# A change to a kernel

A Trainium2 kernel in raw Bass. Each change is traced through the code before it is run; then its result is given, and at the end why.

## The inputs

The reference program's inputs, by name, type and shape:

~~~text
L0_attn_a_x: float32 [16, 256, 128]
L0_attn_a_Wq: float32 [128, 128]
L0_attn_a_bq: float32 [128]
L0_attn_a_Wk: float32 [128, 128]
L0_attn_a_bk: float32 [128]
L0_attn_a_Wv: float32 [128, 128]
L0_attn_a_bv: float32 [128]
L0_attn_a_Wo: float32 [128, 128]
L0_attn_a_bo: float32 [128]
L0_attn_a_rw: float32 [16, 8, 64]
L0_attn_b_Wq: float32 [128, 128]
L0_attn_b_bq: float32 [128]
L0_attn_b_Wk: float32 [128, 128]
L0_attn_b_bk: float32 [128]
L0_attn_b_Wv: float32 [128, 128]
L0_attn_b_bv: float32 [128]
L0_attn_b_Wo: float32 [128, 128]
L0_attn_b_bo: float32 [128]
L0_ffn_wqkv: float32 [2, 128, 1536]
L0_ffn_q_scale: float32 [2, 64]
L0_ffn_k_scale: float32 [2, 64]
L0_ffn_wo: float32 [2, 512, 128]
L0_ffn_ln_g: float32 [2, 128]
L0_ffn_ln_b: float32 [2, 128]
L0_ffn_w1: float32 [2, 128, 682]
L0_ffn_b1: float32 [2, 682]
L0_ffn_w2: float32 [2, 341, 128]
L0_ffn_b2: float32 [2, 128]
~~~

## The kernel

This version passes the check below. Parts that the changes do not touch are left out, as marked.

~~~python
from contextlib import ExitStack, contextmanager
import numpy as np
import concourse.bass as bass
from concourse import mybir
F32 = mybir.dt.float32
F32R = mybir.dt.float32r
BF16 = mybir.dt.bfloat16
ACT = mybir.ActivationFunctionType
ALU = mybir.AluOpType
AX = mybir.AxisListType
P = 128
SEQS, SEQ, DIM = 16, 256, 128
TOK = SEQS * SEQ
PAIR = 2 * SEQ
PAIRS = TOK // PAIR
DEPTH = 2
HEADS, DH, WINDOW = 8, 64, 64
INNER = HEADS * DH
CHUNKS = INNER // P
HID = int(DIM * 4 * 2 / 3)
# ... lines 21 to 28 stand in the diff
    freq = 1.0 / 10000.0 ** (half / DH)
    t = np.arange(SEQ, dtype=np.float64)
    ang = t[:, None] * freq[None]
    base = (half + 0.4 * DH) / (1.4 * DH)
    scale = base[None] ** ((t - SEQ // 2) / (WINDOW // 2))[:, None]
    two = lambda a: np.concatenate([a, a], 1)
    cos, sin, scale = two(np.cos(ang)), two(np.sin(ang)), two(scale)
    sign = np.where(np.arange(DH) < DH // 2, -1.0, 1.0)[None]
    qk_scale = 8.0
    tabs = np.stack([cos * scale * qk_scale, sign * sin * scale * qk_scale, cos / scale, sign * sin / scale], 1)
    return np.ascontiguousarray(tabs.reshape(2, P, 4, DH).transpose(1, 0, 2, 3)).astype(np.float32)
def window_masks():
    i = np.arange(P)[:, None]
    j = np.arange(P)[None]
    m0 = i - j
    m1 = WINDOW + i % WINDOW - j
    return np.concatenate([np.where((d >= 0) & (d <= WINDOW), 0.0, MASKED) for d in (m0, m1)], 1)
def constants():
    return {
        "c_rot": rotary_tables(),
        "c_mask": window_masks().astype(np.float32),
        "c_ident": np.eye(P, dtype=np.float32),
        "c_cent": (np.eye(P) - 1.0 / DIM).astype(np.float32),
        "c_hm": (np.arange(P)[:, None] // A_F == np.arange(16)[None] // A_DK).astype(np.float32),
        "c_mean": np.full((P, P), 1.0 / DIM, np.float32),
        "c_sel": np.stack([np.arange(P)[:, None] // 16 + 8 * h == np.arange(P)[None] // 8 for h in range(2)], 1).astype(np.float32),
        "c_dm": (np.arange(P)[:, None] % 16 == np.arange(16)[None]).astype(np.float32),
    }
def load_block(nc, K):
    with nc.Block() as block:
        @block.sync
        def _(sp):
            sp.dma_start(K.ident[:], K.d["c_ident"]).then_inc(K.s.const_in, 16)
            sp.dma_start(K.tok[:], K.d["L0_attn_a_x"].rearrange("b (u p) c -> p (b u) c", p=P)).then_inc(K.s.x_in, 16)
            sp.dma_start(K.rot[:], K.d["c_rot"]).then_inc(K.s.const_in, 16)
            sp.dma_start(K.rsum[:, 0, 0, 0:2 * P], K.d["c_mask"]).then_inc(K.s.const_in, 16)
            sp.dma_start(K.mean_w[:], K.d["c_mean"]).then_inc(K.s.const_in, 16)
            sp.dma_start(K.cent_w[:], K.d["c_cent"]).then_inc(K.s.const_in, 16)
            sp.wait_ge(K.s.const_in, 16 * 5)
        @block.gpsimd
        def _(pool):
# ... lines 70 to 77 stand in the diff
            pe.wait_ge(K.s.x_in, 16)
            for j in range(PAIRS):
                if j >= 2:
                    pe.wait_ge(K.s.xt_out, j - 1)
                for q in range(4):
                    mm = pe.transpose(K.proj[j % 2][:, q * P:(q + 1) * P], K.tok[:, 4 * j + q, :], K.ident[:])
                mm.then_inc(K.s.xt_done, 1)
        @block.vector
        def _(dve):
            dve.wait_ge(K.s.const_in, 16 * 5)
            dve.tensor_copy(K.mask[:], K.rsum[:, 0, 0, 0:2 * P])
            dve.tensor_copy(K.identb[:], K.ident[:])
            for j in range(PAIRS):
                dve.wait_ge(K.s.xt_done, j + 1)
                dve.tensor_copy(K.X[:, j * PAIR:(j + 1) * PAIR], K.proj[j % 2][:]).then_inc(K.s.xt_out, 1)
def store_block(nc, K):
    with nc.Block() as block:
        @block.vector
        def _(dve):
            for j in range(PAIRS):
                sl = slice(j * PAIR, (j + 1) * PAIR)
                dve.tensor_tensor(K.X[:, sl], K.X[:, sl], K.Y[:, sl], ALU.add).then_inc(K.s.fin_sum, 1)
            for j in range(PAIRS):
                dve.wait_ge(K.s.fin_t, j + 1)
                dve.tensor_copy(K.tok[:, 4 * j:4 * j + 4, :], K.proj[j % 2][:].rearrange("p (q c) -> p q c", c=P)).then_inc(K.s.fin_out, 1)
        @block.tensor
        def _(pe):
            for j in range(PAIRS):
                pe.wait_ge(K.s.fin_sum, j + 1)
                if j >= 2:
                    pe.wait_ge(K.s.fin_out, j - 1)
                for q in range(4):
                    t0 = j * PAIR + q * P
                    mm = pe.transpose(K.proj[j % 2][:, q * P:(q + 1) * P], K.X[:, t0:t0 + P], K.ident[:])
                mm.then_inc(K.s.fin_t, 1)
        @block.sync
        def _(sp):
            out = K.out.rearrange("b (u p) c -> p (b u) c", p=P)
            for j in range(PAIRS):
                sp.wait_ge(K.s.fin_out, j + 1)
                sp.dma_start(out[:, 4 * j:4 * j + 4, :], K.tok[:, 4 * j:4 * j + 4, :]).then_inc(K.s.stored, 16)
            sp.wait_ge(K.s.stored, 16 * PAIRS)
def norm_block(nc, K, n, add_y=False, shift=False, affine=False, split=False):
    S = K.s
    HALF_RUN = PAIRS // 2
    src = K.Y if shift else K.X
    if shift:
        with nc.Block() as block:
            @block.gpsimd
            def _(pool):
                pool.memset(K.lns[:], 0.0)
    with nc.Block() as block:
        @block.gpsimd
        def _(pool):
            with pool.Fori(0, HALF_RUN) as i:
                g = n * HALF_RUN + i
                for b in range(2):
                    t0 = (i * 2 + b) * PAIR
                    if shift:
                        if b == 0:
                            pool.wait_ge(S.ln_cent, 1 + 2 * g)
                        pool.tensor_copy(K.lns[0:64, b], src[0:64, bass.ds(t0, PAIR)])
# ... lines 140 to 142 left out
                    elif add_y:
                        if b == 0:
                            pool.wait_ge(S.ln_cent, 1 + 2 * g)
                        pool.tensor_tensor(K.lns[:, b], K.X[:, bass.ds(t0, PAIR)], K.Y[:, bass.ds(t0, PAIR)], ALU.add).then_inc(S.ln_src, 1)
                    else:
                        if b == 0:
                            pool.wait_ge(S.ln_cent, 1 + 2 * g)
                        pool.tensor_copy(K.lns[:, b], K.X[:, bass.ds(t0, PAIR)]).then_inc(S.ln_src, 1)
# ... lines 151 to 162 left out
        def _(act):
            act.preload_act_table_set("natural_log_exp_and_others")
            with act.Fori(0, HALF_RUN) as i:
# ... lines 166 to 169 left out
                for b in range(2):
                    act.wait_ge(S.ln_var, 2 * g + b + 1)
                    act.activation(K.lnl[:, b], K.sc[b][:], ACT.Ln, bias=K.eps[:]).then_inc(S.ln_log, 1)
                    act.wait_ge(S.ln_log, 2 * g + b + 1)
                    act.activation(K.lnr[:, b], K.lnl[:, b], ACT.Exp, scale=-0.5).then_inc(S.ln_rstd, 1)
        @block.vector
        def _(dve):
            with dve.Fori(0, HALF_RUN) as i:
                g = n * HALF_RUN + i
                for b in range(2):
                    t0 = (i * 2 + b) * PAIR
                    dve.wait_ge(S.ln_mean, 2 * g + b + 1)
                    if add_y:
                        dve.tensor_copy(K.X[:, bass.ds(t0, PAIR)], K.lns[:, b])
                    dve.wait_ge(S.ln_nrm, 1 + 2 * g)
                    dve.tensor_tensor(K.lnd[:, b], K.lns[:, b], K.proj[b][:], ALU.subtract).then_inc(S.ln_cent, 1)
                for b in range(2):
# ... lines 187 to 191 left out
                    if affine:
                        dve.wait_ge(S.ln_nrm, 1 + 2 * g + b + 1)
                        dve.tensor_scalar(K.lng[:, b], K.lnf[:, b], K.colp[:, 0:1], K.colp[:, 1:2], ALU.mult, ALU.add).then_inc(S.ln_aff, 1)
# ... lines 195 to 206 left out
def weights_block(nc, K, l, n):
    S = K.s
# ... lines 209 to 211 left out
    with nc.Block() as block:
# ... lines 213 to 237 left out
        def _(dve):
# ... lines 239 to 242 left out
            dve.tensor_tensor(K.tab[:], K.rot[:], K.cols[:].unsqueeze(1).broadcast_to([P, 2, 4, DH]), ALU.mult)
# ... lines 244 to 248 left out
TILES = 4 * PAIRS
LEAD = 5
FIRST, LAST = -LEAD - 1, TILES + 2
def attention_block(nc, K, n):
    S = K.s
    pt = K.pt
    tokens = lambda t: slice(t * P, (t + 1) * P)
    heads = lambda x: x.rearrange("p (h d) -> p h d", d=DH)
    halves = lambda x: x.rearrange("p (h a d) -> p h a d", a=2, d=DH // 2)
    blocks = lambda x: x.rearrange("p (k j) -> p k j", j=P)
    slot = lambda t: 3 * (t // 2) + 2 * (t % 2)
    with nc.Block() as block:
# ... lines 261 to 283 left out
        def _(pe):
# ... lines 285 to 303 left out
            def scores(i):
# ... lines 305 to 309 left out
                for e in range(2):
                    if i >= 1:
                        pe.wait_ge(S.f_ex, 2 * TILES * n + 2 * (i - 1) + e + 1)
                    pe.matmul(K.sc[e][:].rearrange("p (s k) -> p s k", s=2), K.identb[:],
                              K.mask[:].unsqueeze(1).broadcast_to([P, 2, 2 * P]), start=True, stop=False)
                for s in range(2):
                    for w in (1, 0, 3, 2):
# ... lines 317 to 320 left out
                        for e in range(2):
                            r = slice(e * DH, (e + 1) * DH)
# ... lines 323 to 333 left out
            def attend(i):
# ... lines 335 to 339 left out
                pe.wait_ge(S.f_p1, TILES * n + i + 1)
                pe.wait_ge(S.f_ve, TILES * n + min(i + 5, TILES))
                if i + 5 > TILES:
                    pe.wait_ge(S.f_ot, TILES * n + i)
                for s in range(2):
                    for k, (q0, q1) in enumerate(((0, P), (P, P + 64), (P + 64, SEQ))):
                        for e in range(2):
                            hc = slice((2 * c + e) * DH, (2 * c + e + 1) * DH)
                            blk = 2 * s + min(k, 1)
                            q = slice(0, P) if k == 0 else slice((k - 1) * 64, k * 64)
                            mm = pe.matmul(K.ob[e * DH:(e + 1) * DH, s * SEQ + q0:s * SEQ + q1],
                                           K.v[:, b, 3 * s + k, hc], K.ptb[:, r, e, blk, q], start=True, stop=True)
                mm.then_inc(S.f_pv, 1)
            def turn_tile(i, j, w):
                pe.wait_ge(S.f_scl, 2 * TILES * n + 2 * j + (2, 1)[w])
                if i >= 1:
                    pe.wait_ge((S.f_p0, S.f_p1)[w], TILES * n + i)
                elif j >= 1:
                    pe.wait_ge((S.f_tq, S.f_tk)[w], TILES * n + j)
                for c in range(CHUNKS):
                    mm = pe.transpose(pt[w][:, tokens(c)], K.sm[:, j % 2, w, tokens(c)], K.ident[:])
                mm.then_inc((S.f_ttq, S.f_ttk)[w], 1)
            def project(i):
                p, c = divmod(i, 4)
                pe.wait_ge(S.f_ot, TILES * n + i + 1)
                if c == 0 and p >= 1:
                    pe.wait_ge(S.f_y, PAIRS * n + p)
                pe.matmul(K.ss[:], K.wo[:, c], K.ot[:, c], start=(c == 0), stop=(c == CHUNKS - 1)).then_inc(S.f_wo, 1)
            for i in range(FIRST, LAST):
                if 0 <= i + LEAD < TILES:
                    query_key(i + LEAD)
                if 0 <= i < TILES:
                    scores(i)
                if 0 <= i + 3 < TILES:
                    values(i + 3, i)
                if 1 <= i <= TILES:
                    turn_probabilities(i - 1)
                if 2 <= i:
                    project(i - 2)
                if 0 <= i + LEAD - 1 < TILES:
                    turn_tile(i, i + LEAD - 1, 1)
                if 1 <= i <= TILES:
                    attend(i - 1)
                if 0 <= i + LEAD - 1 < TILES:
                    turn_tile(i, i + LEAD - 1, 0)
        @block.vector
        def _(dve):
            def times_cos(j, w):
                t, r = j % 4, j % 2
                if j >= 2:
                    dve.wait_ge(S.f_sum, 2 * TILES * n + 2 * (j - 2) + w + 1)
                dve.wait_ge(S.f_sq, 2 * TILES * n + 2 * j + w + 1)
                return dve.tensor_tensor(heads(K.m1[:, r, w]), heads(K.proj[w][:]),
                                         K.tab[:, t % 2, 2 * w].unsqueeze(1).broadcast_to([P, HEADS, DH]), ALU.mult)
            def times_sin(j, w):
                t, r = j % 4, j % 2
                if j >= 2:
                    dve.wait_ge(S.f_sum, 2 * TILES * n + 2 * (j - 2) + w + 1)
                dve.wait_ge(S.f_sq, 2 * TILES * n + 2 * j + w + 1)
                return dve.tensor_tensor(halves(K.m2[:, r, w]), halves(K.proj[w][:])[:, :, ::-1],
                                         K.tab[:, t % 2, 2 * w + 1].rearrange("p (a d) -> p a d", a=2).unsqueeze(1).broadcast_to(
# ... lines 401 to 411 stand in the diff
                    dve.tensor_reduce(K.nmax[:, e], blocks(K.sc[e][:]), AX.X, ALU.max, negate=True).then_inc(S.f_mx, 1)
            def keep_probabilities(i):
                dve.wait_ge(S.f_pt, 2 * TILES * n + 2 * i + 1)
                if i >= 2:
                    dve.wait_ge(S.f_pv, TILES * n + i - 1)
                dve.tensor_copy(K.ptb[:, i % 2, 0], blocks(pt[0][:])).then_inc(S.f_p0, 1)
            def inverses(i):
                dve.wait_ge(S.f_ex, 2 * TILES * n + 2 * i + 2)
                dve.reciprocal(K.rden[:, i % 2], K.den[:, i % 2]).then_inc(S.f_rd, 1)
            def keep_keys(j):
                q, t = divmod(j, 4)
                dve.wait_ge(S.f_ttk, TILES * n + j + 1)
                if q >= 2 and t == 0:
                    dve.wait_ge(S.f_sc, 2 * TILES * n + 8 * (q - 1))
                dve.tensor_copy(K.kT[:, q % 2, :, tokens(t)], blocks(pt[1][:])).then_inc(S.f_tk, 1)
            def residual(p):
                sl = slice(p * PAIR, (p + 1) * PAIR)
                dve.wait_ge(S.f_wo, TILES * n + 4 * (p + 1))
                dve.tensor_tensor(K.Y[:, sl], K.ss[:], K.Y[:, sl], ALU.add).then_inc(S.f_y, 1)
            def high_parts(q):
                dve.wait_ge((S.f_h0, S.f_h1)[q % 2], 16 * PAIRS * n + 32 * (q // 2 + 1))
                if q >= 2:
                    dve.wait_ge(S.f_v, TILES * n + 4 * (q - 1))
                dve.tensor_copy(K.hhi[:, q % 2], K.hs[:, q % 2]).then_inc(S.f_hi, 1)
            for i in range(FIRST, LAST):
                j = i + LEAD
                if 0 <= j < TILES:
                    times_sin(j, 0)
                if 0 <= i < TILES:
                    maxima(i)
                if 1 <= i <= TILES:
                    keep_probabilities(i - 1)
                if 0 <= j < TILES:
                    times_cos(j, 0).then_inc(S.f_m, 1)
                    times_cos(j, 1)
                    times_sin(j, 1).then_inc(S.f_m, 1)
                    norms(j)
                if 0 <= i < TILES:
                    inverses(i)
                if 0 <= j - 1 < TILES:
                    keep_keys(j - 1)
                if i % 4 == 1 and i >= 5:
                    residual((i - 5) // 4)
                if i % 4 == 2 and 0 <= (i + LEAD + 1) // 4 < PAIRS:
                    high_parts((i + LEAD + 1) // 4)
        @block.scalar
        def _(act):
            act.preload_act_table_set("natural_log_exp_and_others")
            def squares(j):
                for w in range(2):
                    act.wait_ge(S.f_q, 2 * TILES * n + 2 * j + w + 1)
                    if w == 0 and j >= 1:
                        act.wait_ge(S.f_ss, TILES * n + j)
                    act.activation(K.sq[:, w], K.proj[w][:], ACT.Square).then_inc(S.f_sq, 1)
            def exponentials(i):
                r = i % 2
                for e in range(2):
                    act.wait_ge(S.f_mx, 2 * TILES * n + 2 * i + e + 1)
                    if e == 0 and i >= 2:
                        act.wait_ge(S.f_pt, 2 * TILES * n + 2 * (i - 1))
                    for k in range(4):
                        ins = act.activation(K.prob[:, r, e, k], K.sc[e][:, tokens(k)], ACT.Exp,
                                             bias=K.nmax[:, e, k:k + 1], accum_out=K.den[:, r, e, k:k + 1])
                    ins.then_inc(S.f_ex, 1)
            def keep_probabilities(i):
                act.wait_ge(S.f_pt, 2 * TILES * n + 2 * i + 2)
                if i >= 2:
                    act.wait_ge(S.f_pv, TILES * n + i - 1)
                act.copy(K.ptb[:, i % 2, 1], blocks(pt[1][:])).then_inc(S.f_p1, 1)
            def keep_output(i):
                act.wait_ge(S.f_pv, TILES * n + i + 1)
                if i >= 4:
                    act.wait_ge(S.f_wo, TILES * n + i - 3)
                act.copy(K.ot[:, i % 4], K.ob[:]).then_inc(S.f_ot, 1)
            def keep_values(m):
                q, t = divmod(m, 4)
                act.wait_ge(S.f_v, TILES * n + m + 1)
# ... lines 489 to 501 stand in the diff
                if q >= 2 and t == 0:
                    act.wait_ge(S.f_sc, 2 * TILES * n + 8 * (q - 1))
                act.copy(K.qT[:, q % 2, :, tokens(t)], blocks(pt[0][:])).then_inc(S.f_tq, 1)
            for i in range(FIRST, LAST):
                j = i + LEAD
                if 0 <= j < TILES:
                    squares(j)
                if 0 <= i + 3 < TILES:
                    keep_values(i + 3)
                if 1 <= i <= TILES:
                    keep_probabilities(i - 1)
                if 0 <= i < TILES:
                    exponentials(i)
                if 1 <= i <= TILES:
# ... lines 516 to 523 stand in the diff
                r = i % 2
                for e in range(2):
                    pool.wait_ge(S.f_rd, TILES * n + i + 1)
                    pool.tensor_tensor(K.prob[:, r, e], K.prob[:, r, e], K.rden[:, r, e].unsqueeze(2).broadcast_to([P, 4, P]),
                                       ALU.mult).then_inc(S.f_pn, 1)
            def sums(j):
                r = j % 2
                for w in range(2):
                    pool.wait_ge(S.f_m, 2 * TILES * n + 2 * j + w + 1)
# ... lines 533 to 538 stand in the diff
                    pool.wait_ge(S.f_sum, 2 * TILES * n + 2 * j + w + 1)
                    pool.wait_ge(S.f_rn, TILES * n + j + 1)
                    pool.tensor_tensor(heads(K.sm[:, r, w]), heads(K.sm[:, r, w]),
                                       K.rnt[:, r, w * HEADS:(w + 1) * HEADS].unsqueeze(2).broadcast_to([P, HEADS, DH]),
                                       ALU.mult).then_inc(S.f_scl, 1)
            def low_parts(q):
                pool.wait_ge(S.f_hi, PAIRS * n + q + 1)
                pool.tensor_tensor(K.hlo[:, q % 2], K.hs[:, q % 2], K.hhi[:, q % 2].bitcast(F32), ALU.subtract).then_inc(S.f_lo, 1)
            for i in range(FIRST, LAST):
                j = i + LEAD
# ... lines 549 to 554 stand in the diff
                if i % 4 == 2 and 0 <= (i + LEAD + 1) // 4 < PAIRS:
                    low_parts((i + LEAD + 1) // 4)
SHIFTS = ((0, 1), (1, 2), (2, 4), (4, 6), (6, 8))
def mlp_block(nc, K, n):
    S = K.s
    NM = len(HID_CHUNKS)
    UPS = NM * PAIRS
    cent = (K.pt[0], K.pt[1], K.sc[0], K.sc[1])
    var = (K.ss, K.ob)
    pair = lambda p: slice(p * PAIR, (p + 1) * PAIR)
    with nc.Block() as block:
        @block.sync
        def _(sp):
            for k, (p0, p1) in enumerate(SHIFTS):
                c0, c1 = p0 * PAIR, p1 * PAIR
                sp.dma_start(K.shifted[0:64, c0:c1], K.Y[0:64, c0:c1]).then_inc(S.g_h[k], 16)
                sp.dma_start(K.shifted[64:128, c0:c1].rearrange("p (s t) -> p s t", t=SEQ)[:, :, 1:SEQ],
                             K.Y[64:128, c0:c1].rearrange("p (s t) -> p s t", t=SEQ)[:, :, 0:SEQ - 1]).then_inc(S.g_h[k], 16)
        @block.gpsimd
        def _(pool):
            pool.memset(K.shifted[64:128].rearrange("p (s t) -> p s t", t=SEQ)[:, :, 0:1], 0.0).then_inc(S.g_z, 1)
        @block.tensor
        def _(pe):
            def centre(p):
                for k, (p0, p1) in enumerate(SHIFTS):
                    if p == p0:
                        pe.wait_ge(S.g_h[k], 32 * n + 32)
                if p == 0:
                    pe.wait_ge(S.g_z, n + 1)
                if p >= 4:
                    pe.wait_ge(S.g_t, PAIRS * n + p - 3)
                pe.matmul(cent[p % 4][:], K.cent_w[:], K.shifted[:, pair(p)], start=True, stop=True).then_inc(S.g_ct, 1)
            def variance(p):
                pe.wait_ge(S.g_sq, PAIRS * n + p + 1)
                if p >= 2:
                    pe.wait_ge(S.g_ln, PAIRS * n + p - 1)
                pe.matmul(var[p % 2][:], K.mean_w[:], K.lnq[:, p % 2], start=True, stop=True).then_inc(S.g_var, 1)
            def up(x):
                p, m = divmod(x, NM)
                h0, hn = HID_CHUNKS[m]
                b = p % 2
                if m == 0:
                    pe.wait_ge(S.g_lo, PAIRS * n + p + 1)
                for side in (1, 0):
                    bank = (K.proj if side else K.sc)[x % 2]
                    if x >= 2:
                        pe.wait_ge(S.gl if side else S.u, UPS * n + x - 1)
                    elif side == 0:
                        pe.wait_ge(S.g_t, PAIRS * n + PAIRS)
                    lo = side * HID + h0
                    pe.matmul(bank[0:hn, :], K.w1_hi[:, lo:lo + hn], K.hhi[:, b], start=True, stop=False)
                    pe.matmul(bank[0:hn, :], K.w1_hi[:, lo:lo + hn], K.hlo[:, b], start=False, stop=False)
                    pe.matmul(bank[0:hn, :], K.w1_lo[:, lo:lo + hn], K.hhi[:, b], start=False, stop=True).then_inc(S.up, 1)
            def down(x):
                p, m = divmod(x, NM)
                hn = HID_CHUNKS[m][1]
                pe.wait_ge(S.u, UPS * n + x + 1)
                if m == 0:
                    if p >= 1:
                        pe.wait_ge(S.ff_y, PAIRS * n + p)
                    else:
                        pe.wait_ge(S.g_ln, PAIRS * n + PAIRS)
# ... lines 617 to 629 left out
        def _(act):
# ... lines 631 to 636 left out
            def inverse_root(p):
                act.wait_ge(S.g_var, PAIRS * n + p + 1)
                act.activation(K.lnl[:, p % 2], var[p % 2][:], ACT.Ln, bias=K.eps[:]).then_inc(S.g_ln, 1)
# ... lines 640 to 642 left out
                act.activation(K.lnr[:, p % 2], K.lnl[:, p % 2], ACT.Exp, scale=-0.5).then_inc(S.g_rs, 1)
            def gelu(x):
# ... lines 645 to 649 left out
                act.activation(K.gl[0:hn, x % 2], K.proj[x % 2][0:hn, :], ACT.Gelu,
                               bias=K.colb[0:hn, 2 * m + 1:2 * m + 2]).then_inc(S.gl, 1)
# ... lines 652 to 660 left out
        def _(dve):
# ... lines 662 to 665 left out
            def split(p):
# ... lines 667 to 670 left out
                dve.tensor_scalar(K.hhi[:, b], K.normed[:, pair(p)], K.colp[:, 1:2], None, ALU.add).then_inc(S.g_hi, 1)
                dve.wait_ge(S.g_hi, PAIRS * n + p + 1)
                dve.scalar_tensor_tensor(K.hlo[:, b], K.normed[:, pair(p)], K.colp[:, 1:2], K.hhi[:, b].bitcast(F32),
                                         ALU.add, ALU.subtract).then_inc(S.g_lo, 1)
            def gate(x):
# ... lines 676 to 681 left out
                dve.scalar_tensor_tensor(K.u[0:hn, x % 2], K.sc[x % 2][0:hn, :], K.colb[0:hn, 2 * m:2 * m + 1],
                                         K.gl[0:hn, x % 2], ALU.add, ALU.mult).then_inc(S.u, 1)
            def residual(p):
                dve.wait_ge(S.dn, UPS * n + NM * (p + 1))
                dve.scalar_tensor_tensor(K.Y[:, pair(p)], K.ob[:], K.colp[:, 2:3], K.Y[:, pair(p)], ALU.add, ALU.add).then_inc(S.ff_y, 1)
# ... lines 687 to 701 left out
def linear_attention_block(nc, K, A):
    S = K.s
# ... lines 704 to 730 left out
    with nc.Block() as block:
# ... lines 732 to 837 left out
        def _(act):
            act.preload_act_table_set("natural_log_exp_and_others")
            def keep(g, w):
# ... lines 841 to 843 left out
                act.activation((A.q, A.k)[w][:, g % 2], proj[:], ACT.Identity, bias=A.b[:, w:w + 1]).then_inc(S.a_qk, 1)
# ... lines 845 to 853 left out
            def inverse(g):
                act.wait_ge(S.a_o, 2 * g + 2)
                act.activation(A.lnd[:], den[:], ACT.Ln, bias=A.eps[:]).then_inc(S.a_ln, 1)
# ... lines 857 to 859 left out
                act.activation(A.rd[:], A.lnd[:], ACT.Exp, scale=-1.0).then_inc(S.a_rd, 1)
# ... lines 861 to 878 left out
        def _(pool):
            for g in range(PAIRS):
                for x in range(4):
                    a, jp = divmod(x, 2)
                    for kk in range(2):
# ... lines 884 to 886 left out
                        pool.tensor_tensor(part, part, A.eps[:].unsqueeze(2).broadcast_to([P, 2, 256]), ALU.add).then_inc(S.a_ke, 1)
        @block.vector
        def _(dve):
            def keep_values(g):
# ... lines 891 to 893 left out
                dve.tensor_tensor(A.v[:, g % 2, :, :, 0:16], proj[:].rearrange("p (t m d) -> p t m d", t=4, d=16),
                                  A.bv[:].rearrange("p (m d) -> p m d", d=16).unsqueeze(1).broadcast_to([P, 4, A_M, 16]),
                                  ALU.add).then_inc(S.a_v, 1)
            def positive(g, x):
                a, jp = divmod(x, 2)
                for kk in range(2):
# ... lines 900 to 903 left out
                    dve.tensor_scalar(A.qp[:, g % 2, m], maps[2 + kk][:], 0.0, A_EPS, ALU.max, ALU.add).then_inc(S.a_qe, 1)
# ... lines 905 to 907 left out
            def select(g):
# ... lines 909 to 911 left out
                for r in range(2):
                    ins = dve.tensor_tensor(A.k2[:, :, r, :, 16 * r:16 * r + 16],
                                            kvt[:].rearrange("p (s r c d) -> p s r c d", s=2, r=2, d=16)[:, :, r],
                                            A.hm[:].unsqueeze(1).unsqueeze(1).broadcast_to([P, 2, A_M, 16]), ALU.mult)
# ... lines 916 to 921 left out
            def residual(g):
                sl = slice(g * PAIR, (g + 1) * PAIR)
                dve.wait_ge(S.a_w, g + 1)
                dve.scalar_tensor_tensor(K.X[:, sl], num[:], A.b[:, 2:3], K.X[:, sl], ALU.add, ALU.add).then_inc(S.a_x, 1)
# ... lines 926 to 953 left out
B_SCALE = float(np.float32(1.0 / np.sqrt(DIM)))
def column_attention_block(nc, K, B):
    S = K.s
# ... lines 957 to 979 left out
    with nc.Block() as block:
# ... lines 981 to 991 left out
        def _(dve):
            with dve.Fori(0, PAIRS) as g:
                sl = bass.ds(g * PAIR, PAIR)
                for j in range(2):
                    dve.wait_ge(S.b_proj, 3 * g + j + 1)
                    dve.wait_ge(S.b_lo, 1 + 2 * g + j)
                    dve.tensor_scalar(B.full[:, j], K.proj[j][:], B_SCALE, B.bs[:, j:j + 1], ALU.mult, ALU.add).then_inc(S.b_full, 1)
                dve.wait_ge(S.b_proj, 3 * g + 3)
                dve.tensor_scalar(K.Y[:, sl], K.sc[0][:], B.b[:, 2:3], None, ALU.add).then_inc(S.b_full, 1)
# ... lines 1001 to 1022 left out
    with nc.Block() as block:
# ... lines 1024 to 1114 left out
        def _(dve):
            def maxima(q, G):
                for n, c in enumerate(B_ORDER):
                    dve.wait_ge(S.b_sc, 1 + 16 * q + 4 * G + n + 1)
                    dve.tensor_reduce(B.nm[:, 4 * (G % 2) + c], score_banks[c][:].rearrange("p (b a) -> p b a", b=2),
                                      AX.X, ALU.max, negate=True).then_inc(S.b_mx, 1)
# ... lines 1121 to 1128 left out
            def widen(q):
                dve.wait_ge(S.b_tr, 1 + q + 1)
                dve.wait_ge(S.b_r, 1 + q)
                for ah in range(2):
                    src = K.pt[0][:, ah * P:(ah + 1) * P].rearrange("p (c k) -> p c k", k=32)[:, :, 0:4]
                    ins = dve.tensor_tensor(B.z[:, ah].rearrange("p (c k t) -> p c k t", c=4, k=4),
                                            src.unsqueeze(3).broadcast_to([P, 4, 4, B_T]),
                                            B.dm[:].unsqueeze(1).unsqueeze(1).broadcast_to([P, 4, 4, B_T]), ALU.mult)
# ... lines 1137 to 1141 left out
            def residual(q):
                sl = bass.ds(q * SEQ, SEQ)
                dve.wait_ge(S.b_wo, 1 + q + 1)
                dve.scalar_tensor_tensor(K.X[:, sl], K.ob[:, 0:SEQ], B.b[:, 3:4], K.X[:, sl], ALU.add, ALU.add).then_inc(S.b_x, 1)
# ... lines 1146 to 1152 left out
                    take(q - 1, 1 - s)
                maxima(q, 2)
                inverses(q, 1)
                if after:
                    widen(q - 1)
                maxima(q, 3)
                inverses(q, 2)
                if after:
                    weigh(q - 1)
                    residual(q - 1)
            sequence(0, 0, False)
            with dve.Fori(0, PAIRS - 1) as i:
                for s in (1, 0):
                    sequence(2 * i + 2 - s, s, True)
            sequence(SEQS - 1, 1, True)
            inverses(SEQS - 1, 3)
            take(SEQS - 1, 1)
            widen(SEQS - 1)
            weigh(SEQS - 1)
            residual(SEQS - 1)
        @block.scalar
        def _(act):
            act.preload_act_table_set("exp_and_others")
            with act.Fori(0, SEQS) as q:
                for G in range(4):
                    for n, c in enumerate(B_ORDER):
                        slot = 4 * (G % 2) + c
                        act.wait_ge(S.b_mx, 16 * q + 4 * G + n + 1)
                        if n == 0:
                            act.wait_ge(S.b_rs, 1 + 4 * q + G)
                        for bt in range(2):
                            act.activation(B.E[:, slot, bt], score_banks[c][:, bt * SEQ:(bt + 1) * SEQ], ACT.Exp,
                                           bias=B.nm[:, slot, bt:bt + 1], accum_out=B.dn[:, slot, bt:bt + 1]).then_inc(S.b_ex, 1)
class Semaphores:
    def __init__(self, new):
        self.const_in = new("const_in")
        self.x_in = new("x_in")
        self.xt_done = new("xt_done")
        self.xt_out = new("xt_out")
        self.fin_sum = new("fin_sum")
        self.fin_t = new("fin_t")
        self.fin_out = new("fin_out")
        self.stored = new("stored")
        self.ln_src = new("ln_src")
        self.ln_mean = new("ln_mean")
        self.ln_cent = new("ln_cent")
        self.ln_sq = new("ln_sq")
        self.ln_var = new("ln_var")
        self.ln_log = new("ln_log")
        self.ln_rstd = new("ln_rstd")
        self.ln_nrm = new("ln_nrm")
        self.ln_aff = new("ln_aff")
        self.ln_hi = new("ln_hi")
        self.w_in = new("w_in")
        self.w_hi = new("w_hi")
        self.f_h0 = new("f_h0")
        self.f_h1 = new("f_h1")
        self.f_hi = new("f_hi")
        self.f_lo = new("f_lo")
        self.f_q = new("f_q")
        self.f_sq = new("f_sq")
# ... lines 1214 to 1220 stand in the diff
        self.f_ttq = new("f_ttq")
        self.f_ttk = new("f_ttk")
        self.f_tq = new("f_tq")
        self.f_tk = new("f_tk")
        self.f_sc = new("f_sc")
        self.f_mx = new("f_mx")
        self.f_ex = new("f_ex")
        self.f_rd = new("f_rd")
        self.f_pn = new("f_pn")
        self.f_pt = new("f_pt")
        self.f_p0 = new("f_p0")
        self.f_p1 = new("f_p1")
        self.f_pv = new("f_pv")
        self.f_ot = new("f_ot")
        self.f_v = new("f_v")
        self.f_ve = new("f_ve")
        self.f_vm0 = new("f_vm0")
        self.f_vm1 = new("f_vm1")
        self.f_wo = new("f_wo")
        self.f_y = new("f_y")
        self.g_z = new("g_z")
        self.g_h = [new(f"g_h{k}") for k in range(len(SHIFTS))]
        self.g_ct = new("g_ct")
        self.g_sq = new("g_sq")
        self.g_var = new("g_var")
        self.g_ln = new("g_ln")
        self.g_rs = new("g_rs")
        self.g_t = new("g_t")
        self.g_hi = new("g_hi")
        self.g_lo = new("g_lo")
        self.up = new("up")
        self.gl = new("gl")
        self.u = new("u")
        self.dn = new("dn")
        self.ff_y = new("ff_y")
        self.a_zero = new("a_zero")
        self.a_in = new("a_in")
        self.a_whi = new("a_whi")
        self.a_q = new("a_q")
        self.a_qk = new("a_qk")
        self.a_v = new("a_v")
        self.a_fk = new("a_fk")
        self.a_fq = new("a_fq")
        self.a_kr = new("a_kr")
        self.a_ke = new("a_ke")
        self.a_qe = new("a_qe")
        self.a_kv = new("a_kv")
        self.a_kve = new("a_kve")
        self.a_t = new("a_t")
        self.a_k2 = new("a_k2")
        self.a_o = new("a_o")
        self.a_ln = new("a_ln")
        self.a_rd = new("a_rd")
        self.a_on = new("a_on")
        self.a_w = new("a_w")
        self.a_x = new("a_x")
        self.b_in = new("b_in")
        self.b_whi = new("b_whi")
        self.b_full = new("b_full")
        self.b_proj = new("b_proj")
        self.b_lo = new("b_lo")
        self.b_hi = new("b_hi")
        self.b_out = new("b_out")
        self.b_ld0 = new("b_ld0")
        self.b_ld1 = new("b_ld1")
        self.b_sc = new("b_sc")
        self.b_ex = new("b_ex")
        self.b_rd = new("b_rd")
        self.b_rc = new("b_rc")
        self.b_rs = new("b_rs")
        self.b_kh = new("b_kh")
        self.b_tr = new("b_tr")
        self.b_mx = new("b_mx")
        self.b_r = new("b_r")
        self.b_z = new("b_z")
        self.b_o = new("b_o")
        self.b_wo = new("b_wo")
        self.b_x = new("b_x")
        self.primed = (self.ln_cent, self.ln_nrm, self.b_full, self.b_lo, self.b_out, self.b_sc, self.b_rc,
                       self.b_tr, self.b_wo, self.b_x, self.b_r, self.b_o, self.b_rs, self.b_rs) + 8 * (self.b_ex,)
class Bag:
    pass
def ffn(nc, K, rep):
    with ExitStack() as ctx:
        def sb(name, shape, dt=F32):
            return ctx.enter_context(nc.sbuf_tensor(f"ffn{rep}_" + name, shape, dt))
        K.wqkv_hi = sb("wqkv_hi", [P, 3, INNER], F32R)
        K.wqkv_lo = sb("wqkv_lo", [P, 3, INNER], F32R)
        K.w1_hi = sb("w1_hi", [P, 6 * P], F32R)[:, 0:2 * HID]
        K.w1_lo = sb("w1_lo", [P, 6 * P], F32R)[:, 0:2 * HID]
        K.wo = sb("wo", [P, CHUNKS, P])
        K.w2 = sb("w2", [P, 3, P])
        K.colb = sb("colb", [P, 6])
        K.cols = sb("cols", [P, 4, DH])
        K.tab = sb("tab", [P, 2, 4, DH])
# ... lines 1316 to 1324 stand in the diff
        K.rden = sb("rden", [P, 2, 2, 4])
        K.prob = sb("prob", [P, 2, 2, 4, P])
        K.ptb = sb("ptb", [P, 2, 2, 4, P])
        K.ot = sb("ot", [P, CHUNKS, PAIR])
        K.m1, K.m2, K.sm = K.pa, K.pb, K.rsum
        K.sq, K.hs = K.rn[:, 0], K.rn[:, 1]
        K.qT = sb("qT", [P, 2, CHUNKS, PAIR])
        K.kT = sb("kT", [P, 2, CHUNKS, PAIR])
        K.normed, K.shifted = (x[:].rearrange("p b c t -> p (b c t)") for x in (K.qT, K.kT))
        K.stage = K.v[:].rearrange("p a b c -> p (a b c)")
        K.stage1 = K.ot[:].rearrange("p a b -> p (a b)")[:, 0:2 * HID]
        with nc.Block() as block:
            @block.gpsimd
            def _(pool):
                pool.memset(K.hs, 0.0)
        with nc.Fori(0, DEPTH) as l:
            n = rep * DEPTH + l
            weights_block(nc, K, l, n)
            attention_block(nc, K, n)
            mlp_block(nc, K, n)
def linear_attention(nc, K):
    with ExitStack() as ctx:
        def sb(name, shape, dt=F32):
            return ctx.enter_context(nc.sbuf_tensor("linear_" + name, shape, dt))
        A = Bag()
        A.w = sb("w", [P, 4, P])
        A.b = sb("b", [P, 3])
        A.eps = sb("eps", [P, 1])
        A.bv = sb("bv", [P, P])
        A.hm = sb("hm", [P, 16])
        A.bd = sb("bd", [P, 4 * A_F])
        A.w_hi = sb("w_hi", [P, 3, P], F32R)
        A.w_lo = sb("w_lo", [P, 3, P], F32R)
        A.q = sb("q", [P, 2, PAIR])
        A.k = sb("k", [P, 2, PAIR])
        A.v = sb("v", [P, 2, 4, A_M, 32])
        A.kp = sb("kp", [P, 4, A_HEADS * A_F])
        A.qp = sb("qp", [P, 2, A_M, PAIR])
        A.kvs = sb("kvs", [P, PAIR])
        A.k2 = sb("k2", [P, 2, 2, A_M, 32])
        A.lnd = sb("lnd", [P, PAIR])
        A.rd = sb("rd", [P, PAIR])
        A.on = sb("on", [P, PAIR])
        linear_attention_block(nc, K, A)
def column_attention(nc, K):
    with ExitStack() as ctx:
        def sb(name, shape, dt=F32):
            return ctx.enter_context(nc.sbuf_tensor("column_" + name, shape, dt))
        B = Bag()
        B.w = sb("w", [P, 4, P])
        B.b = sb("b", [P, 4])
        B.bs = sb("bs", [P, 2])
        B.w_hi = sb("w_hi", [P, 3, P], F32R)
        B.w_lo = sb("w_lo", [P, 3, P], F32R)
        B.full = sb("full", [P, 2, PAIR])
        B.hi = sb("hi", [P, 2, PAIR], F32R)
        B.lo = sb("lo", [P, 2, PAIR], F32R)
        B.qs = sb("qs", [P, 2, B_G, B_RUN], F32R)
        B.ks = sb("ks", [P, 2, B_G, B_RUN], F32R)
        B.kh = sb("kh", [P, 2, B_RUN // B_T, SEQ], F32R)
        B.E = sb("E", [P, 8, 2, SEQ])
        B.nm = sb("nm", [P, 8, 2])
        B.dn = sb("dn", [P, 8, 2])
        B.rd = sb("rd", [P, 4, 4, 2, 4])
        B.r = sb("r", [P, SEQ])
        B.z = sb("z", [P, 2, SEQ])
        B.sel = sb("sel", [P, 2, P])
        B.dm = sb("dm", [P, B_T])
        B.o = B.full[:, 0, 0:SEQ]
        B.scr = nc.dram_tensor("qk_parts", [4, P, TOK], F32, kind="Internal").ap()
        column_attention_block(nc, K, B)
@contextmanager
def split_parts(nc, K, stage):
    with nc.sbuf_tensor(stage + "_HI", [P, TOK], F32R) as K.HI, nc.sbuf_tensor(stage + "_LO", [P, TOK], F32R) as K.LO:
        yield
def build(nc, d, out):
    with ExitStack() as ctx:
        K = Bag()
        K.d, K.out = d, out
        K.s = Semaphores(lambda name: ctx.enter_context(nc.semaphore(name)))
        def sb(name, shape, dt=F32):
            return ctx.enter_context(nc.sbuf_tensor(name, shape, dt))
        def ps(name):
            return ctx.enter_context(nc.psum_tensor(name, [P, 512], F32))
        K.X = sb("X", [P, TOK])
        K.Y = sb("Y", [P, TOK])
        K.tok = K.Y[:].rearrange("p (j c) -> p j c", c=P)
        K.ident = sb("ident", [P, P])
        K.identb = sb("identb", [P, P], BF16)
        K.rot = sb("rot", [P, 2, 4, DH])
        K.mask = sb("mask", [P, 2 * P], BF16)
# ... lines 1416 to 1423 stand in the diff
        K.pb = sb("pb", [P, 2, 2, PAIR])
        K.rsum = sb("rsum", [P, 2, 2, PAIR])
        K.lns, K.lnd, K.lnq, K.lnl, K.lnr, K.lnf, K.lng = (
            K.pa[:, 0], K.pa[:, 1], K.pb[:, 0], K.pb[:, 1], K.rsum[:, 0], K.rsum[:, 1], K.rn[:, 0])
        K.gl = K.pa[:, 0]
        K.u = K.pa[:, 1]
        K.proj = [ps("proj0"), ps("proj1")]
        K.sc = [ps("sc0"), ps("sc1")]
        K.pt = [ps("pt0"), ps("pt1")]
        K.ss, K.ob = ps("ss"), ps("ob")
        load_block(nc, K)
        with split_parts(nc, K, "linear"):
            K.split_n = 0
            norm_block(nc, K, 0, split=True)
            linear_attention(nc, K)
        norm_block(nc, K, 1)
        ffn(nc, K, 0)
        with split_parts(nc, K, "column"):
            K.split_n = 1
            norm_block(nc, K, 2, add_y=True, split=True)
            column_attention(nc, K)
        norm_block(nc, K, 3)
        ffn(nc, K, 1)
        store_block(nc, K)
OUT_SHAPE = (SEQS, SEQ, DIM)
def kernel(**inputs):
    import concourse.bacc as bacc
    from concourse.bass_utils import run_bass_kernel_spmd
    nc = bacc.Bacc("TRN2", target_bir_lowering=False, num_devices=1)
    arrays = {k: np.ascontiguousarray(v) for k, v in inputs.items()} | constants()
    d = {k: nc.dram_tensor(k, a.shape, mybir.dt.from_np(a.dtype), kind="ExternalInput").ap() for k, a in arrays.items()}
    out = nc.dram_tensor("out", OUT_SHAPE, F32, kind="ExternalOutput").ap()
    build(nc, d, out)
    r = run_bass_kernel_spmd(nc, [arrays], core_ids=[0])
    return r.results[0]["out"]
~~~

## The check

Each version is built for the chip and then run in the instruction-level simulator with its race detector on. The run must end, and the outputs must be finite and agree with the reference within bounds. A version can fail by a data race, a semaphore race, a deadlock, NaN or inf, wrong values, a read of memory that it has not written, or a refusal by the build. The simulator fills memory that was never written with NaN and refuses most reads of bytes that still belong to an earlier tile. The race detector takes semaphore waits and drains, with what follows from them, as order. Queue order serves between TensorE's matmuls and transposes, except in the row-tile case below; on another engine it does not order a compute instruction's write after an earlier compute instruction's read, whatever the distance. It also counts as data races, when nothing orders them, two engines on one PSUM bank and 32-partition quadrant, reads included; two matmuls from different row tiles of one tiling mode into one bank and quadrant; and two Pool instructions in which different Q7 cores both read or both write the same 16 partitions, the cores being counted from each operand's start partition. A wait on an engine's compute instruction covers its earlier compute instructions. Most reads of SBUF or PSUM bytes last written under another tensor's name are refused, padding included.

## Change 1, to the kernel above

~~~diff
--- before.py
+++ after.py
@@ -21,8 +21,6 @@
 HID_CHUNKS = [(0, P), (P, P), (2 * P, HID - 2 * P)]
 EPS_LN = 1e-5
 MASKED = -1e30
-SS_SCALE = 2.0 ** 40
-SS_BIAS = 2.0 ** -64
 NORM_MIN = 1e-24
 def rotary_tables():
     half = np.arange(0, DH, 2, dtype=np.float64)
@@ -70,8 +68,7 @@
             for semaphore in K.s.primed:
                 pool.sem_inc(semaphore, 1)
             pool.memset(K.eps[:], EPS_LN)
-            pool.memset(K.ssb[:], SS_BIAS)
-            pool.memset(K.rsb[:], float(20.0 * np.log(2.0)))
+            pool.memset(K.mhalf[:], -0.5)
         @block.tensor
         def _(pe):
             pe.wait_ge(K.s.const_in, 16 * 5)
@@ -401,11 +398,11 @@
                                              [P, HEADS, 2, DH // 2]), ALU.mult)
             def norms(j):
                 dve.wait_ge(S.f_sq, 2 * TILES * n + 2 * j + 2)
-                dve.tensor_reduce(K.ss16[:], K.sq.rearrange("p w (h d) -> p (w h) d", d=DH), AX.X, ALU.add).then_inc(S.f_ss, 1)
+                if j >= 2:
+                    dve.wait_ge(S.f_rn, TILES * n + j - 1)
+                dve.tensor_reduce(K.ss16[:, j % 2], K.sq.rearrange("p w (h d) -> p (w h) d", d=DH), AX.X, ALU.add).then_inc(S.f_ss, 1)
                 dve.wait_ge(S.f_ss, TILES * n + j + 1)
-                if j >= 1:
-                    dve.wait_ge(S.f_ln, TILES * n + j)
-                dve.tensor_scalar(K.ssc[:], K.ss16[:], NORM_MIN, None, ALU.max).then_inc(S.f_cl, 1)
+                dve.tensor_scalar(K.ssc[:, j % 2], K.ss16[:, j % 2], NORM_MIN, None, ALU.max).then_inc(S.f_cl, 1)
             def maxima(i):
                 for e in range(2):
                     dve.wait_ge(S.f_sc, 2 * TILES * n + 2 * i + e + 1)
@@ -489,13 +486,6 @@
                 if q >= 2 and t == 0:
                     act.wait_ge(S.f_pv, TILES * n + 4 * (q - 1))
                 act.copy(K.v[:, q % 2, slot(t)], K.ob[:]).then_inc(S.f_ve, 1)
-            def inverse_norms(j):
-                act.wait_ge(S.f_cl, TILES * n + j + 1)
-                act.activation(K.lss[:], K.ssc[:], ACT.Ln, scale=SS_SCALE, bias=K.ssb[:]).then_inc(S.f_ln, 1)
-                act.wait_ge(S.f_ln, TILES * n + j + 1)
-                if j >= 2:
-                    act.wait_ge(S.f_scl, 2 * TILES * n + 2 * (j - 1))
-                act.activation(K.rnt[:, j % 2], K.lss[:], ACT.Exp, scale=-0.5, bias=K.rsb[:]).then_inc(S.f_rn, 1)
             def keep_queries(j):
                 q, t = divmod(j, 4)
                 act.wait_ge(S.f_ttq, TILES * n + j + 1)
@@ -516,8 +506,6 @@
                     keep_output(i - 1)
                 if 0 <= j - 1 < TILES:
                     keep_queries(j - 1)
-                if 0 <= j < TILES:
-                    inverse_norms(j)
         @block.gpsimd
         def _(pool):
             def normalise(i):
@@ -533,6 +521,10 @@
                     if j >= 2:
                         pool.wait_ge((S.f_ttq, S.f_ttk)[w], TILES * n + j - 1)
                     pool.tensor_tensor(K.sm[:, r, w], K.m1[:, r, w], K.m2[:, r, w], ALU.add).then_inc(S.f_sum, 1)
+            def inverse_norms(j):
+                r = j % 2
+                pool.wait_ge(S.f_cl, TILES * n + j + 1)
+                pool.tensor_tensor(K.rnt[:, r], K.ssc[:, r], K.mhalf[:].broadcast_to([P, 2 * HEADS]), ALU.pow).then_inc(S.f_rn, 1)
             def scale(j):
                 r = j % 2
                 for w in (1, 0):
@@ -549,6 +541,7 @@
                 if 1 <= i <= TILES:
                     normalise(i - 1)
                 if 0 <= j - 1 < TILES:
+                    inverse_norms(j - 1)
                     scale(j - 1)
                 if 0 <= j < TILES:
                     sums(j)
@@ -1214,7 +1207,6 @@
         self.f_m = new("f_m")
         self.f_ss = new("f_ss")
         self.f_cl = new("f_cl")
-        self.f_ln = new("f_ln")
         self.f_rn = new("f_rn")
         self.f_sum = new("f_sum")
         self.f_scl = new("f_scl")
@@ -1316,9 +1308,8 @@
         K.hhi = sb("hhi", [P, 2, PAIR], F32R)
         K.hlo = sb("hlo", [P, 2, PAIR], F32R)
         K.v = sb("v", [P, 2, 6, INNER])
-        K.ss16 = sb("ss16", [P, 2 * HEADS])
-        K.ssc = sb("ssc", [P, 2 * HEADS])
-        K.lss = sb("lss", [P, 2 * HEADS])
+        K.ss16 = sb("ss16", [P, 2, 2 * HEADS])
+        K.ssc = sb("ssc", [P, 2, 2 * HEADS])
         K.rnt = sb("rnt", [P, 2, 2 * HEADS])
         K.nmax = sb("nmax", [P, 2, 4])
         K.den = sb("den", [P, 2, 2, 4])
@@ -1416,8 +1407,7 @@
         K.mean_w = sb("mean_w", [P, P])
         K.cent_w = sb("cent_w", [P, P])
         K.eps = sb("eps", [P, 1])
-        K.ssb = sb("ssb", [P, 1])
-        K.rsb = sb("rsb", [P, 1])
+        K.mhalf = sb("mhalf", [P, 1])
         K.colp = sb("colp", [P, 3])
         K.rn = sb("rn", [P, 2, 2, PAIR])
         K.pa = sb("pa", [P, 2, 2, PAIR])
~~~

### Trace

1. The diff, in order.
- Constants: `SS_SCALE` and `SS_BIAS` go; `NORM_MIN` stays.
- `load_block`: the Pool memsets of `K.ssb` and `K.rsb` become one memset of `K.mhalf` to -0.5.
- DVE `norms`: `K.ss16` and `K.ssc` are indexed by `j % 2`; the `f_ln` wait is replaced by `f_rn >= TILES*n + j - 1` for j >= 2, placed before the reduce.
- ACT: `inverse_norms` and its call go.
- Pool: a new `inverse_norms` with `ALU.pow` writes `K.rnt[:, r]` and increments `f_rn`; it is called for j-1 just before `scale(j - 1)`.
- Semaphores: `f_ln` goes.
- Buffers: `ss16` and `ssc` become [P, 2, 16], `lss` goes; `ssb` and `rsb` become `mhalf` [P, 1].

2. Arithmetic. The old path was exp(-0.5·ln(2^40·x + 2^-64) + 20·ln 2), which is x^-0.5 up to a negligible bias. The new path is x^(-0.5), with x = max(ss, 1e-24). At the floor this is 1e12, finite in fp32, and x is never zero or negative, so pow gives no NaN. The scale agrees with the old one.

3. Operands of the new instruction. `K.rnt[:, r]` is [P, 16], `K.ssc[:, r]` is [P, 16], and `K.mhalf[:].broadcast_to([P, 2 * HEADS])` spreads a size-1 free dimension to 16. All three are in SBUF, so the PSUM ban on GpSimd is not touched, and every operand starts at partition 0 over 128 partitions, so each Q7 core stays on its own 16. The Trainium skill does not say whether `pow` is among Pool's elementwise operations; nothing printed forbids it. This remains a residual doubt rather than a fault.

4. First write of `K.mhalf`: `pool.memset(K.mhalf[:], -0.5)` in `load_block`, a full [P, 1], many blocks before attention. Its reader is Pool in a later Block, after waits such as `pool.wait_ge(S.ln_cent, ...)` and the rest of the norm chain. The name keeps its bytes, being allocated at build level. Closed.

5. Read after write on `ss16` and `ssc`. DVE reduces into slot j%2, increments `f_ss`, then `dve.wait_ge(S.f_ss, TILES * n + j + 1)` precedes the clamp. The clamp increments `f_cl`; Pool does `pool.wait_ge(S.f_cl, TILES * n + j + 1)`. For n=0, j=0 the values are 1 and 1; for j=17, 18 and 18; for j=31 (TILES=32), 32 and 32. Both orders hold.

6. Can the clamp of j overwrite `ssc[r]` while Pool still reads it for j-2? The wait before the reduce is `f_rn >= TILES*n + j - 1`. `inverse_norms(k)` brings `f_rn` to k+1, so the threshold j-1 means k = j-2 has completed. At j=2 it is 1, at j=17 it is 16, at j=31 it is 30. The same wait covers `ss16[r]`: `inverse_norms(j-2)` itself followed `f_cl` j-1, hence the clamp of j-2 had read `ss16[r]`. At j=0 and 1 of a later layer, the earlier users are in the previous layer's attention block, with the MLP and weights blocks in between. Closed for both slots.

7. Write after read on `rnt`, the place where a removed wait matters. The old ACT code held `act.wait_ge(S.f_scl, 2 * TILES * n + 2 * (j - 1))`. Now Pool writes `rnt[r]` for j, and Pool's `scale(j-2)` read that slot earlier. Queue order alone does not order this write after that read. Is there another path? Pool at iteration i runs `sums(j)`, and at iteration i+1 runs `inverse_norms(j)`. `sums(j)` holds `pool.wait_ge((S.f_ttq, S.f_ttk)[w], TILES * n + j - 1)` for both w when j >= 2. Count j-1 is `turn_tile` of j-2. That function first does `pe.wait_ge(S.f_scl, 2 * TILES * n + 2 * j + (2, 1)[w])`, with its own j equal to j-2: 2(j-2)+2 for w=0 and 2(j-2)+1 for w=1. Since `scale` runs w in the order (1, 0), these are both scale instructions of j-2.

8. Numbers for that path. j=2: `sums(2)` waits for `f_ttq >= 1` and `f_ttk >= 1`; PE tile 0 waited for `f_scl >= 2` and `>= 1`; then `inverse_norms(2)` writes slot 0. j=17: `f_ttq >= 16`, needing `f_scl >= 32`, which is tile 15's second scale. j=31: `f_ttq >= 30`, needing `f_scl >= 60`, tile 29. The read is finished before the write every time, so the lost `f_scl` wait is replaced.

9. Read after write on `rnt` on the same engine: `scale` keeps `pool.wait_ge(S.f_rn, TILES * n + j + 1)`, now met by the immediately preceding Pool instruction. That is the completion wait that the Trainium skill's GPSIMD page asks for between dependent Pool instructions.

10. Waits that left ACT. The removed `f_cl` wait also placed ACT behind DVE's `norms(j)`. The next `sq` write is guarded by `act.wait_ge(S.f_ss, TILES * n + j)` in `squares`. The other ACT writes have their own: `prob` and `den` through `f_pt` 2(i-1), which follows the turns of i-2 and through `f_pn` and `f_rd` the reciprocal's read of `den`; `ptb` through `f_pv`; `ot` through `f_wo`; `v` through `f_pv`; `qT` through `f_sc`. The lines of `turn_probabilities` and `query_key` are left out, and the diff does not alter them. None of the printed ACT accesses rested on the removed waits.

11. Can the new DVE wait on `f_rn` close a cycle? DVE at iteration i needs Pool's `inverse_norms(j-2)`, which is in Pool's iteration i-1. Before it, Pool runs `normalise(i-2)`, needing `f_rd` i-1 from DVE's iteration i-2, and the pow needs `f_cl` j-1 from DVE's iteration i-1. Pool's iteration i-2 needs `f_m` and `f_hi` from DVE's iteration i-2 and PE tile j-4. All are earlier. Forward, `scale(j-1)` in Pool's iteration i needs DVE's norms of iteration i-1, earlier still, and PE's `turn_tile` of j-1 follows it. At the start, j=0 has no `f_rn` wait; j=1 runs `inverse_norms(0)` in Pool; j=2 waits for 1. At the end, i=28 gives j=33, where j-1=32 is out of range, and j=32 runs tile 31. No cycle.

12. Semaphores: `f_rn` has increments from Pool alone, TILES per layer, matching `TILES * n`. Space grows by less than 100 bytes per partition. The removed names occur in no remaining printed line.

13. Weighing. No printed access is left unordered. The riskiest new access is Pool's write of `rnt[:, r]` over the slot read by `scale(j-2)`, closed by `pool.wait_ge((S.f_ttq, S.f_ttk)[w], TILES * n + j - 1)` in `sums(j)`. The remaining doubt is acceptance of `ALU.pow` on Pool, so a build refusal would be the likeliest way to be wrong. The forecast is a pass.

Verdict before the run: it passes the check (chance of passing: 86 in 100).

### Result

The version passed the check. It also gave the right result on a Trainium2 chip.

## Why change 1 passed

A near version failed with a data race:

~~~text
RaceCondition: Single-core race (core 0)
WRITE(ffn0_ss16) without proper synchronization with prior op READ(ffn0_ss16) which is DVE instruction #188, but this WRITE is only synchronized with DVE instructions through #187.
Prior Instruction I-5248 : DVE TensorScalarPtr wait:S[f_ss]>=R[DVE_tmp_5245] out=[dt.float32@ffn0_ssc_set:[[32, 128], [1, 16]]] in=[dt.float32@ffn0_ss16_set:[[16, 128], [1, 16]], 0.000000000000000000000001] op0=AluOpType.max reverse0=False op1=AluOpType.bypass reverse1=False apply_transpose=False is_tensor_scalar_addr=False is_scalar_tensor_tensor=False is_tensor_tensor_scan=False negate_second_output=False  update:S[f_cl]++1
[cut]
~~~

From that version to this one:

~~~diff
--- before.py
+++ after.py
@@ -399,9 +399,9 @@
             def norms(j):
                 dve.wait_ge(S.f_sq, 2 * TILES * n + 2 * j + 2)
-                dve.tensor_reduce(K.ss16[:], K.sq.rearrange("p w (h d) -> p (w h) d", d=DH), AX.X, ALU.add).then_inc(S.f_ss, 1)
-                dve.wait_ge(S.f_ss, TILES * n + j + 1)
                 if j >= 2:
                     dve.wait_ge(S.f_rn, TILES * n + j - 1)
-                dve.tensor_scalar(K.ssc[:, j % 2], K.ss16[:], NORM_MIN, None, ALU.max).then_inc(S.f_cl, 1)
+                dve.tensor_reduce(K.ss16[:, j % 2], K.sq.rearrange("p w (h d) -> p (w h) d", d=DH), AX.X, ALU.add).then_inc(S.f_ss, 1)
+                dve.wait_ge(S.f_ss, TILES * n + j + 1)
+                dve.tensor_scalar(K.ssc[:, j % 2], K.ss16[:, j % 2], NORM_MIN, None, ALU.max).then_inc(S.f_cl, 1)
             def maxima(i):
                 for e in range(2):
@@ -1309,5 +1309,5 @@
         K.hlo = sb("hlo", [P, 2, PAIR], F32R)
         K.v = sb("v", [P, 2, 6, INNER])
-        K.ss16 = sb("ss16", [P, 2 * HEADS])
+        K.ss16 = sb("ss16", [P, 2, 2 * HEADS])
         K.ssc = sb("ssc", [P, 2, 2 * HEADS])
         K.rnt = sb("rnt", [P, 2, 2 * HEADS])
~~~

The tightest place is the reuse of `K.ss16` on DVE. The reduce of tile j writes a slot that an earlier clamp, `dve.tensor_scalar(K.ssc[:, j % 2], K.ss16[:, j % 2], NORM_MIN, ...)`, has read. The check states that queue order outside TensorE does not order a write after an earlier read.

Here the line is `dve.wait_ge(S.f_rn, TILES * n + j - 1)`, placed before the reduce. That count is reached when Pool's `inverse_norms(j-2)` completes. Pool had first waited for `f_cl` at TILES*n + j - 1, so the clamp of j-2 had finished reading slot j % 2. With two slots, j-2 is the last earlier reader.

The near version keeps one `ss16` and puts the `f_rn` wait after the reduce. Its reduce of tile 1 follows the clamp of tile 0 on the same memory with nothing waiting for that clamp. The message names this: a WRITE of `ffn0_ss16` against the READ by DVE instruction #188, TensorScalarPtr with `max`, synchronized only through #187. Moving the wait up alone would cover the clamp of j-2, not j-1, so the second slot is what removes this race.

Another reuse, `rnt`, is held by `pool.wait_ge((S.f_ttq, S.f_ttk)[w], TILES * n + j - 1)` in `sums`, since `turn_tile` waits for both `f_scl` increments of j-2.

The trace in hindsight. The forecast was right. Step 6 decided it: it closes `ss16` through `f_rn`, then `f_cl`, a chain that reaches the clamp of j-2, which is enough only with two slots; steps 7 and 8 close `rnt`. One statement is false. Step 11: "the pow needs `f_cl` j-1 from DVE's iteration i-1." The count j-1 comes from the clamp of tile j-2, in `norms(j-2)`, which DVE runs in iteration i-2. That is earlier still, so the step's conclusion, no cycle, stands. Step 9 puts the GPSIMD page's rule too widely: the page asks for the wait where a different Q7 core wrote the partitions that are read, and here each core stays on its own 16. The result settles step 3's doubt: `ALU.pow` on Pool builds and also gave the right result on the chip. Step 10 rests partly on left-out lines of `turn_probabilities` and `query_key`.

To carry over. When a change removes a cross-engine wait or moves a step to another engine, check for each reused scratch slot that a wait or a drain (a Block's end included) before the next write covers the last read of that slot, same-engine reads included, and that slot count and wait distance agree.
